# A change to a kernel

A Trainium2 kernel in raw Bass. Each change is traced through the code before it is run; then its result is given, and at the end why.

## The inputs

The reference program's inputs, by name, type and shape:

~~~text
L0_attn_x: float32 [2, 4096, 512]
L0_attn_time_maa_x: float32 [512]
L0_attn_time_maa: float32 [4, 1, 1, 512]
L0_attn_maa_w1: float32 [128, 512]
L0_attn_maa_w2: float32 [4, 32, 512]
L0_attn_decay_w1: float32 [64, 512]
L0_attn_decay_w2: float32 [64, 512]
L0_attn_aaa_w1: float32 [16, 512]
L0_attn_aaa_w2: float32 [16, 512]
L0_attn_kkk_w1: float32 [16, 512]
L0_attn_kkk_w2: float32 [16, 512]
L0_attn_gate_w1: float32 [128, 512]
L0_attn_gate_w2: float32 [128, 512]
L0_attn_ma_w1: float32 [16, 512]
L0_attn_ma_w2: float32 [16, 512]
L0_attn_mk_w1: float32 [16, 512]
L0_attn_mk_w2: float32 [16, 512]
L0_attn_time_decay: float32 [512]
L0_attn_time_faaaa: float32 [512]
L0_attn_time_aaaaa: float32 [512]
L0_attn_time_misc_a: float32 [512]
L0_attn_time_misc_k: float32 [512]
L0_attn_Wr: float32 [512, 512]
L0_attn_Wk: float32 [512, 512]
L0_attn_Wv: float32 [512, 512]
L0_attn_Wo: float32 [512, 512]
L0_attn_ln_w: float32 [512]
L0_attn_ln_b: float32 [512]
L0_ffn_weight_q: int8 [512, 512]
L0_ffn_weight_scale: float32 [512]
L0_ffn_bias: float32 [512]
~~~

## The kernel

This version passes the check below. Parts that the changes do not touch are left out, as marked.

~~~python
from contextlib import ExitStack
import concourse.bass as bass
from concourse import mybir
F32 = mybir.dt.float32
BF16 = mybir.dt.bfloat16
I32 = mybir.dt.int32
ALU = mybir.AluOpType
ACT = mybir.ActivationFunctionType
AX = mybir.AxisListType
P = 128
HS = 32
CHUNK = 32
HALF = CHUNK // 2
TB = 64
DECAY_SCALE = -0.6065306597126334
LN_EPS = 1e-5
GN_EPS = 64e-5
KK_FLOOR = 1e-24
SIG_FLOOR = 2.0 ** -60
SS_SCALE = 2.0 ** 20
LN_SS_SCALE = 20 * 0.6931471805599453
Q_EPS = 1e-6
ROUND = 1.5 * 2.0 ** 23
ONE_WA, ONE_MA, ONE_MK = 80, 112, 48
def count(i, per_tile, k):
    return i * per_tile + k
def rwkv_ffn_kernel(nc, a, out):
    B, T, C = a["x"].shape
    KB = C // P
    QH = P // HS
    NC = TB // CHUNK
    G = KB * B * NC
    GS = KB * B
    TOK = B * TB
    W = KB * TOK
    NT = T // TB
    assert TOK == P and W == 512 and C % P == 0
    with ExitStack() as ctx:
        def sb(name, shape, dt=F32):
            return ctx.enter_context(nc.sbuf_tensor(name, shape, dt))
        def sem(name):
            return ctx.enter_context(nc.semaphore(name))
# ... lines 43 to 53 left out
        AAA, MA, KKK, MK = range(4)
        w_gate2 = sb("w_gate2", [P, C])
        maa_x, faaaa, ln_w, ln_b = (sb(n, [P, KB]) for n in ("maa_x", "faaaa", "ln_w", "ln_b"))
        maa = sb("maa", [P, 4, KB])
        ffn_scale, ffn_bias = sb("ffn_scale", [P, C]), sb("ffn_bias", [P, C])
        ident = sb("ident", [P, P])
        ident_bf = sb("ident_bf", [P, P], BF16)
        ident32 = sb("ident32", [P, HS])
        faaaa_T = sb("faaaa_T", [P, KB, HS])
        mask_b = sb("mask_b", [P, 2, CHUNK])
        mask_k = sb("mask_k", [P, 2, CHUNK])
        mask_half = sb("mask_half", [P, CHUNK])
        ident_half = sb("ident_half", [P, HALF])
        chunk_reset = sb("chunk_reset", [P, W], BF16)
        one_wa, one_k = sb("one_wa", [P, 1]), sb("one_k", [P, 1])
# ... lines 69 to 81 left out
        XWA, XK, XV, XRG = range(4)
# ... lines 83 to 97 left out
        val = sb("val", [P, W])
# ... lines 99 to 103 left out
        def in_spare(groups):
            lo_, hi_ = spare_used[0], spare_used[0] + groups * HS
            assert hi_ <= KB * C * 2
            spare_used[0] = hi_
            return spare[:, lo_:hi_].rearrange("p (g t) -> p g t", t=HS)
        vT = sb("vT", [P, G, HS])
        vT_raw = in_spare(G)
        v_sum = sb("v_sum", [P, G])
        qk = in_spare(G)
        qkT = sb("qkT", [P, G, HS])
        rk = sb("rk", [P, G])
        stacked = sb("stacked", [P, 2, G, 2, HS])
        streamed = sb("streamed", [P, 3, 2, G, CHUNK])
        first = sb("first", [P, G, 4, CHUNK])
        pw = sb("pw", [P, G, 2, CHUNK])
        pt = in_spare(G)
        te = in_spare(G)
        km = spare[:, spare_used[0]:spare_used[0] + 3 * G * CHUNK].rearrange("p (j g t) -> p j g t", j=3, t=CHUNK)
        bt2, kt2 = (in_spare(2 * G).rearrange("p (g h) t -> p g h t", h=2) for _ in range(2))
        tx = sb("tx", [P, G, CHUNK])
# ... lines 124 to 126 left out
        rkv = sb("rkv", [P, W])
# ... lines 128 to 139 left out
        fb = [ctx.enter_context(nc.psum_tensor(f"bank{n}", [P, 512], F32)) for n in range(4)]
        bank_a, bank_b = (ctx.enter_context(nc.psum_tensor(f"bank_{n}", [P, 1024], F32)) for n in "ab")
        MIX_BANK = (1, 3, 2, 0)
# ... lines 143 to 153 left out
         a_lnss, a_rn, a_ew, a_v, a_r) = (
            sem(f"a_{n}") for n in
            "xn carry xT lo hid hg z sig a ma mk k sq lnsig p pinv lnss rn ew v r".split())
        g_rs1, g_xm, g_keep, g_kp, g_kz, g_kkp = (sem(f"g_{n}") for n in "rs1 xm keep kp kz kkp".split())
        (p_sb, p_sk, p_pw, p_t4, p_t, p_rhs, p_u, p_s, p_g) = (
            sem(f"p_{n}") for n in "sb sk pw t4 t rhs u s g".split())
        (v_vraw, v_vsum, v_vT, v_qkT, v_rk, v_blT, v_klT, v_pm, v_km, v_e, v_ptT, v_sums, v_te, v_t4, v_tx,
         v_teT, v_t, v_rhs, v_state, v_rkv) = (
            sem(f"v_{n}") for n in
            "vraw vsum vT qkT rk blT klT pm km e ptT sums te t4 tx teT t rhs state rkv".split())
        a_pw, a_u, a_y, a_g, a_b2, a_k2, a_vT2 = (sem(f"a_{n}") for n in "pw u y g b2 k2 vT2".split())
        g_qk, g_qkf, g_rkv, g_aqs = (sem(f"g_{n}") for n in "qk qkf rkv aqs".split())
        keys_moved, queries_moved = (sem(f"{n}_moved") for n in ("keys", "queries"))
        p_o, p_qT, p_ffn = (sem(f"p_{n}") for n in "o qT ffn".split())
        (v_ysqT, v_yvar, v_yrs, v_z1, v_yg, v_x2, v_st2, v_x2n, v_qs, v_q1, v_q2, v_ffn) = (
            sem(f"v_{n}") for n in "ysqT yvar yrs z1 yg x2 st2 x2n qs q1 q2 ffn".split())
        a_ysq, a_lnv, a_rstd, a_affine, a_qT = (sem(f"a_{n}") for n in "ysq lnv rstd affine qT".split())
        g_z3, g_rs2, g_x2b, g_out = (sem(f"g_{n}") for n in "z3 rs2 x2b out".split())
        x_tiles = a["x"].rearrange("b (n t) c -> n b t c", t=TB)
        out_tiles = out.rearrange("b (n t) c -> n b t c", t=TB)
        def rows(name):
            return a[name].rearrange("(k p) n -> p k n", p=P)
        R1 = a["decay_w1"].shape[1]
        R2 = a["aaa_w1"].shape[1]
        RG = a["maa_w2"].shape[1]
        LIN = 64
# ... lines 180 to 211 left out
        MIX_LOADED = 16 * (len(mix_loads) + len(mix_padded_loads))
        PROJECT_LOADED = 16 * len(project_loads)
        LOADED = 16 * len(other_loads)
        block = ctx.enter_context(nc.Block())
        def quad(h):
            return slice(HS * h, HS * h + HS)
        def two_heads(h):
            return slice(2 * HS * h, 2 * HS * h + 2 * HS)
        def pairs(bank):
            return bank[:].rearrange("p (g j t) -> p g j t", j=2, t=CHUNK)
        RHS, OUT, NEW, SOL = range(4)
        def step_bank(c):
            return (bank_b, bank_a)[c]
        def step_part(c, part):
            return step_bank(c)[:].rearrange("p (g j t) -> p g j t", j=4, t=CHUNK)[:, :, part, :]
        POWERS = 3
        @block.sync
        def _(sp):
            def load_x(i):
                sp.wait_ge(a_xn, count(i, 1, 0))
                for b in range(B):
                    sp.dma_start(xin[b * TB:(b + 1) * TB, :], x_tiles[i, b]).then_inc(x_loaded, 16)
            def load_residual(m):
                sp.wait_ge(stored, count(m, 32, 0))
                sp.wait_ge(g_x2b, count(m, 1, 0))
                sp.wait_ge(v_x2n, count(m, 1, 0))
                for b in range(B):
                    sp.dma_start(xres[b * TB:(b + 1) * TB, :], x_tiles[m, b]).then_inc(res_loaded, 16)
            def store(m):
                sp.wait_ge(g_out, count(m, 1, 1))
                for b in range(B):
                    sp.dma_start(out_tiles[m, b], o_sb[b * TB:(b + 1) * TB, :]).then_inc(stored, 16)
# ... lines 244 to 257 left out
            def move_queries(m):
                sp.wait_ge(g_aqs, count(m, 1, 1))
                sp.wait_ge(p_rhs, count(m, NC, 0))
                for pair in range(2):
                    sp.dma_start(streamed[P // 2:, :, pair], aq_state[two_heads(pair)]).then_inc(queries_moved, 16)
            def move_keys(m):
                sp.wait_ge(v_km, count(m, 1, 1))
                sp.wait_ge(v_klT, count(m, 1, 1))
                sp.wait_ge(p_rhs, count(m, NC, 0))
                for pair in range(2):
                    sp.dma_start(streamed[:P // 2, :, pair], km[two_heads(pair)]).then_inc(keys_moved, 16)
            def tile_step(i, mix=True, project=True, solve=True, finish=True):
                m, n = i - 1, i - 2
                if solve:
                    move_queries(m)
                    move_keys(m)
                if mix and i + 2 < NT:
                    load_x(i + 2)
                if finish:
                    store(n)
                    if n + 1 < NT:
                        load_residual(n + 1)
# ... lines 280 to 289 left out
        def _(pool):
            steps = [0]
            def then(ins):
                steps[0] += 1
                ins.then_inc(pool_const, 1)
                pool.wait_ge(pool_const, steps[0])
            def keep(t, base, per_row, per_col, compare=ALU.is_ge, fill=0.0):
                then(pool.affine_select(out=t, in_=t, compare_op=compare, fill=fill, base=base,
                                        pattern=[[per_col, t.shape[1]]], channel_multiplier=per_row))
# ... lines 299 to 320 left out
                then(pool.memset(ss_shift[:], 0.5 * LN_SS_SCALE))
                then(pool.memset(chunk_reset[:].rearrange("p (g t) -> p g t", t=CHUNK)[:, :, 0:1], 0.0))
                pool.memset(stacked[:], 0.0).then_inc(v_state, 1)
                pool.memset(xT[:, :, :, 0:1], 0.0).then_inc(const_done, 1)
            def masks():
                then(pool.memset(ident32[:], 0.0))
                for t in (mask_b, mask_k, mask_half):
                    then(pool.memset(t[:], 1.0))
                for h in range(QH):
                    q = quad(h)
                    keep(ident32[q, :], 0, 1, -1, ALU.not_equal, 1.0)
                    keep(mask_k[q, 0, :], -1, -1, 1)
                    keep(mask_k[q, 1, :], 0, -1, 1)
                    keep(mask_b[q, 0, :], -1, -1, 1)
                    keep(mask_b[q, 0, HALF:], -HALF, 1, 0)
                    keep(mask_b[q, 1, :], 0, -1, 1)
                    keep(mask_half[q, 0:HALF], HALF - 1, -1, 0)
                    keep(mask_half[q, HALF:], -HALF, 1, 0)
                nc.gpsimd.tensor_tensor(ident_half[:], ident32[:, 0:HALF], ident32[:, HALF:],
                                        ALU.add).then_inc(pool_const, 1)
                steps[0] += 1
                pool.wait_ge(pool_const, steps[0])
                nc.gpsimd.tensor_tensor(first[:, :, 1, HALF:], ident_half[:].unsqueeze(1).to_broadcast([P, G, HALF]),
                                        ident_half[:].unsqueeze(1).to_broadcast([P, G, HALF]),
                                        ALU.mult).then_inc(masks_done, 1)
            def by_chunk(t):
                return t[:].rearrange("p (g t) -> p g t", t=CHUNK)
            def mul(out_, in0, in1):
                return nc.gpsimd.tensor_tensor(out_, in0, in1, ALU.mult)
            def add(out_, in0, in1):
                return nc.gpsimd.tensor_tensor(out_, in0, in1, ALU.add)
            def norm_rstd(i):
                pool.wait_ge(v_st1, count(i, 3, 3))
                nc.gpsimd.tensor_tensor(rs1[:, 1:2], rs1[:, 0:1], minus_half[:], ALU.pow).then_inc(g_rs1, 1)
            def mixed_inputs(i, first, last):
                for n in range(first, last + 1):
                    pool.wait_ge(v_xm, count(i, 4, n + 1))
                    add(xm[n][:], xm[n][:], xT[:, :, :, 1:]).then_inc(g_xm, 1)
            def kept_keys(i):
                pool.wait_ge(v_k, count(i, 1, 0))
                pool.wait_ge(a_a, count(i, 1, 1))
                pool.wait_ge(a_ma, count(i, 1, 1))
                mul(kept[:], ga[:], gma[:]).then_inc(g_keep, 1)
            def undecayed(i):
                pool.wait_ge(a_pinv, count(i, 1, 1))
                mul(kmod[:], by_chunk(kraw), pinv[:, :, 1:]).then_inc(g_kp, 1)
                pool.wait_ge(v_kkn, count(i, 1, 1))
                mul(kkp[:], by_chunk(kk), pinv[:, :, 1:]).then_inc(g_kkp, 1)
                pool.wait_ge(g_kp, count(i, 1, 1))
                pool.wait_ge(a_ew, count(i, 1, 1))
                mul(kmod[:], kmod[:], by_chunk(z)).then_inc(g_kz, 1)
            def bonus(m):
                pool.wait_ge(v_q, count(m, 1, 1))
                mul(qk, aq[:, 1], kt[:]).then_inc(g_qk, 1)
            def weighted_bonus(m):
                pool.wait_ge(v_qkT, count(m, 1, 1))
                by_block = qkT[:].rearrange("p (k n) t -> p k n t", k=KB)
                mul(by_block, by_block, faaaa_T[:].unsqueeze(2).to_broadcast([P, KB, B * NC, HS])).then_inc(g_qkf, 1)
            def bonus_values(m):
                pool.wait_ge(v_rk, count(m, 1, 1))
                mul(qkT[:], vT_raw, rk[:].unsqueeze(2).to_broadcast([P, G, HS])).then_inc(g_rkv, 1)
            def state_queries(m):
                pool.wait_ge(v_q, count(m, 1, 1))
                pool.wait_ge(queries_moved, count(m, 32, 0))
                whole = pinv[:, :, 0:1]
                mul(aq_state[:, 0:2], aq[:], whole.unsqueeze(1).to_broadcast([P, 2, G, CHUNK]))
                mul(aq_state[:, 2], ident32[:].unsqueeze(1).to_broadcast([P, G, HS]),
                    whole.to_broadcast([P, G, HS])).then_inc(g_aqs, 1)
            def add_bonus(n):
                pool.wait_ge(a_affine, count(n, 1, 1))
                add(yc[:], yc[:], rkv[:]).then_inc(g_z3, 1)
            def norm2_rstd(n):
                pool.wait_ge(v_st2, count(n, 3, 3))
                nc.gpsimd.tensor_tensor(rs2[:, 1:2], rs2[:, 0:1], minus_half[:], ALU.pow).then_inc(g_rs2, 1)
            def residual_bias(n):
                add(x2b[:], xres[:], ffn_bias[:]).then_inc(g_x2b, 1)
            def finish_rows(n):
                pool.wait_ge(g_x2b, count(n, 1, 1))
                pool.wait_ge(v_ffn, count(n, 1, 1))
                add(o_sb[:], o_sb[:], x2b[:]).then_inc(g_out, 1)
            def tile_step(i, mix=True, project=True, solve=True, finish=True):
                j, m, n = i + 1, i - 1, i - 2
                if mix:
                    norm_rstd(j)
                if solve:
                    state_queries(m)
                if project:
                    kept_keys(i)
                if solve:
                    bonus(m)
                if finish:
                    add_bonus(n)
                if solve:
                    weighted_bonus(m)
                if project:
                    undecayed(i)
                if solve:
                    bonus_values(m)
                if finish:
                    norm2_rstd(n)
                    residual_bias(n)
                if mix:
                    mixed_inputs(j, XWA, XRG)
                if finish:
                    finish_rows(n)
# ... lines 426 to 430 left out
            pool.wait_ge(loaded, LOADED)
            pool.wait_ge(ffn_done, 2)
            tile_step(1, finish=False)
            for i in range(2, NT - 1):
# ... lines 435 to 439 left out
        def _(act):
            def run(out_, in_, func, **kw):
                return nc.scalar.activation(out_, in_, func, **kw)
            def normalised(i):
                act.wait_ge(v_shift1, count(i, 1, 1))
                act.wait_ge(p_lo, count(i, 1, 0))
                run(xn[:], xin[:], ACT.Identity, scale=rs1[:, 1:2], bias=shift1[:]).then_inc(a_xn, 1)
            def front_transposed(i):
                act.wait_ge(g_xm, count(i, 4, 0))
                act.wait_ge(v_mix, count(i, 1, 0))
                run(xT[:, :, :, 0:1], xT[:, :, :, TB:TB + 1], ACT.Copy).then_inc(a_carry, 1)
                act.wait_ge(a_carry, count(i, 1, 1))
                act.wait_ge(p_xT, count(i, 1, 1))
                run(xT[:, :, :, 1:], fb[3][:].rearrange("p (k b t) -> p k b t", k=KB, b=B),
                    ACT.Copy).then_inc(a_xT, 1)
            def low_rank(i):
                act.wait_ge(p_lo, count(i, 1, 1))
                run(lo[:], fb[3][:, 0:TOK], ACT.Tanh).then_inc(a_lo, 1)
            def hidden(i, n):
                act.wait_ge(p_hid, count(i, 2, n + 1))
                if n == 0:
                    run(hid[0][0:LIN, :], fb[3][0:LIN, 0:TOK], ACT.Tanh)
                    run(hid[0][LIN:, :], fb[3][LIN:, 0:TOK], ACT.Identity, bias=one_wa[LIN:, :]).then_inc(a_hid, 1)
                else:
                    run(hid[1][0:HS, :], fb[2][0:HS, 0:TOK], ACT.Tanh)
                    run(hid[1][HS:, :], fb[2][HS:LIN, 0:TOK], ACT.Identity, bias=one_k[HS:LIN, :]).then_inc(a_hid, 1)
            def gate_hidden(i):
                act.wait_ge(p_hg, count(i, 1, 1))
                run(hid[2][:], fb[1][:, 0:TOK], ACT.Tanh).then_inc(a_hg, 1)
            def keys(i):
                act.wait_ge(p_k, count(i, 1, 1))
                act.wait_ge(g_kp, count(i, 1, 0))
                run(kraw[:], fb[0][:], ACT.Copy, scale=-1.0).then_inc(a_k, 1)
            def decay_gate(i):
                act.wait_ge(p_z, count(i, 1, 1))
                run(z[:], fb[0][:], ACT.Copy).then_inc(a_z, 1)
                run(sig[:], fb[0][:], ACT.Sigmoid).then_inc(a_sig, 1)
            def squares(i):
                act.wait_ge(v_kk, count(i, 1, 1))
                act.wait_ge(v_sqT, count(i, 1, 0))
                if i >= 2:
                    act.wait_ge(v_ysqT, count(i - 2, 1, 1))
                run(sq[:], kk[:], ACT.Square).then_inc(a_sq, 1)
            def a_gate(i):
                act.wait_ge(p_gates, count(i, 1, 1))
                act.wait_ge(v_b, count(i, 1, 0))
                run(ga[:], fb[0][:], ACT.Sigmoid, scale=-1.0).then_inc(a_a, 1)
            def ma_gate(i):
                act.wait_ge(p_gates, count(i, 1, 1))
                run(gma[:], fb[2][:], ACT.Sigmoid, scale=-1.0).then_inc(a_ma, 1)
            def mk_gate(i):
                act.wait_ge(p_gates, count(i, 1, 1))
                run(gmk[:], fb[3][:], ACT.Sigmoid).then_inc(a_mk, 1)
            def log_sigmoid(i):
                act.wait_ge(a_sig, count(i, 1, 1))
                act.wait_ge(v_w, count(i, 1, 0))
                run(lnsig[:], sig[:], ACT.Ln, bias=sig_floor[:]).then_inc(a_lnsig, 1)
            def log_squares(i):
                act.wait_ge(v_ss, count(i, 1, 1))
                run(kss[:], kss[:], ACT.Ln, scale=SS_SCALE).then_inc(a_lnss, 1)
            def exponentials(i):
                act.wait_ge(a_lnss, count(i, 1, 1))
                run(kss[:], kss[:], ACT.Exp, scale=-0.5, bias=ss_shift[:]).then_inc(a_rn, 1)
                act.wait_ge(v_cum, count(i, 1, 1))
                cum_c = cum[:].rearrange("p (g t) -> p g t", t=CHUNK)
                act.wait_ge(g_aqs, count(i, 1, 0))
                run(pinv[:, :, 0:CHUNK], cum_c, ACT.Exp, scale=DECAY_SCALE).then_inc(a_pinv, 1)
                run(pdec[:, :, 0:CHUNK], cum_c, ACT.Exp, scale=-DECAY_SCALE).then_inc(a_p, 1)
            def key_decay(i):
                act.wait_ge(v_wm, count(i, 1, 1))
                run(z[:], z[:], ACT.Exp).then_inc(a_ew, 1)
            def queries(i):
                act.wait_ge(p_r, count(i, 1, 1))
                act.wait_ge(v_q, count(i, 1, 0))
                run(r_raw[:], fb[2][:].rearrange("p (g t) -> p g t", t=CHUNK), ACT.Copy).then_inc(a_r, 1)
            def values(i):
                act.wait_ge(p_v, count(i, 1, 1))
                act.wait_ge(v_vraw, count(i, 1, 0))
                run(val[:], fb[1][:], ACT.Copy).then_inc(a_v, 1)
            def power(m, k):
                act.wait_ge(p_pw, count(m, POWERS, k + 1))
                run(pw[:, :, 0, :], pairs(bank_a)[:, :, 0, :], ACT.Copy).then_inc(a_pw, 1)
            def by_parity(out_, in_):
                run(out_[:, :, 0, :], in_, ACT.Identity, scale=parity[:, 0:1])
                return run(out_[:, :, 1, :], in_, ACT.Identity, scale=parity[:, 1:2])
            def solution(m, c):
                act.wait_ge(p_u, count(m, NC, c + 1))
                by_parity(u2, step_part(c, SOL)).then_inc(a_u, 1)
            def removal_pairs(m):
                act.wait_ge(v_b, count(m, 1, 1))
                act.wait_ge(p_sb, count(m, 1, 0))
                act.wait_ge(keys_moved, count(m, 32, 0))
                by_parity(bt2, bt[:]).then_inc(a_b2, 1)
            def key_pairs(m):
                act.wait_ge(v_k, count(m, 1, 1))
                act.wait_ge(p_sk, count(m, 1, 0))
                by_parity(kt2, kt[:]).then_inc(a_k2, 1)
            def value_pairs(m):
                act.wait_ge(v_vT, count(m, 1, 1))
                act.wait_ge(p_rhs, count(m, NC, 0))
                for pair in range(2):
                    for h in range(2):
                        ins = run(stacked[:P // 2, pair, :, h, :], vT[two_heads(pair)], ACT.Identity,
                                  scale=parity[two_heads(pair), h:h + 1])
                ins.then_inc(a_vT2, 1)
            def outputs(m, c):
                act.wait_ge(v_state, count(m, NC, c + 2))
                act.wait_ge(v_z1, count(m, 1, 0))
                run(y_sb[:].rearrange("p (g c t) -> p g c t", c=NC, t=CHUNK)[:, :, c, :],
                    step_part(c, OUT), ACT.Copy).then_inc(a_y, 1)
            def output_gate(m):
                act.wait_ge(p_g, count(m, 1, 1))
                act.wait_ge(v_yg, count(m, 1, 0))
                run(gate[:], fb[2][:], ACT.Copy).then_inc(a_g, 1)
            def squared_heads(n):
                act.wait_ge(a_y, count(n, NC, NC))
                act.wait_ge(v_ysqT, count(n, 1, 0))
                act.wait_ge(v_sqT, min(count(n + 1, 1, 1), NT))
                run(ysq[:], y_sb[:], ACT.Square).then_inc(a_ysq, 1)
            def exp_tables():
                nc.scalar.preload_act_table_set("natural_log_exp_and_others")
            def log_variance(n):
                act.wait_ge(v_yvar, count(n, 1, 1))
                run(gn_var[:], gn_var[:], ACT.Ln, scale=1.0 / HS, bias=gn_eps[:]).then_inc(a_lnv, 1)
            def inverse_deviation(n):
                act.wait_ge(a_lnv, count(n, 1, 1))
                run(gn_var[:], gn_var[:], ACT.Exp, scale=-0.5).then_inc(a_rstd, 1)
            def head_affine(n):
                act.wait_ge(v_z1, count(n, 1, 1))
                for k in range(KB):
                    c = slice(k * TOK, (k + 1) * TOK)
                    ins = run(yc[:, c], yc[:, c], ACT.Identity, scale=ln_w[:, k:k + 1], bias=ln_b[:, k:k + 1])
                ins.then_inc(a_affine, 1)
            def quantised(n):
                act.wait_ge(p_qT, count(n, 1, 1))
                run(qT[:], fb[1][:].bitcast(BF16)[:, 0:W].rearrange("p (k t) -> p k t", k=KB),
                    ACT.Copy).then_inc(a_qT, 1)
# ... lines 577 to 648 left out
        def _(dve):
            V = nc.vector
            def tt(out_, in0, in1, op):
                return V.tensor_tensor(out_, in0, in1, op)
            def by_chunk(t):
                return t[:].rearrange("p (g t) -> p g t", t=CHUNK)
# ... lines 655 to 662 left out
            def norm_shift(i):
                dve.wait_ge(g_rs1, count(i, 1, 1))
                dve.wait_ge(a_xn, count(i, 1, 0))
                V.scalar_tensor_tensor(shift1[:], mv1[:, 0:1], -1.0, rs1[:, 1:2], ALU.mult,
                                       ALU.mult).then_inc(v_shift1, 1)
# ... lines 668 to 675 left out
            def mixed_inputs(i, first, last):
                for n in range(first, last + 1):
                    dve.wait_ge(p_xm, count(i, 1, 1))
                    g = (1, 2, 3, 0)[n]
                    bank = fb[MIX_BANK[n]]
                    for k in range(KB):
                        ins = V.scalar_tensor_tensor(
                            xm[n][:, k], bank[:, k * TOK:(k + 1) * TOK].rearrange("p (b t) -> p b t", b=B),
                            maa[:, g, k:k + 1], xx[:, k], ALU.add, ALU.mult)
                    ins.then_inc(v_xm, 1)
            def removal_keys(i):
                dve.wait_ge(p_gates, count(i, 1, 1))
                dve.wait_ge(a_k, count(i, 1, 1))
                tt(kk[:], fb[1][:], kraw[:], ALU.subtract).then_inc(v_kk, 1)
            def decay_sums(i):
                dve.wait_ge(a_sig, count(i, 1, 1))
                V.tensor_tensor_scan(cum[:, ::-1], chunk_reset[:], sig[:, ::-1], 0.0, ALU.mult,
                                     ALU.add).then_inc(v_cum, 1)
            def key_norm(i):
                dve.wait_ge(a_sq, count(i, 1, 1))
                V.transpose(by_chunk(rn), by_chunk(sq)).then_inc(v_sqT, 1)
                dve.wait_ge(v_sqT, count(i, 1, 1))
                V.tensor_reduce(kss[:], by_chunk(rn), AX.X, ALU.add).then_inc(v_kss, 1)
                dve.wait_ge(v_kss, count(i, 1, 1))
                V.tensor_scalar(kss[:], kss[:], KK_FLOOR, None, ALU.max).then_inc(v_ss, 1)
            def key_decay(i):
                dve.wait_ge(a_lnsig, count(i, 1, 1))
                tt(z[:], z[:], lnsig[:], ALU.min).then_inc(v_w, 1)
                dve.wait_ge(v_w, count(i, 1, 1))
                dve.wait_ge(a_mk, count(i, 1, 1))
                V.scalar_tensor_tensor(z[:], z[:], -0.5, gmk[:], ALU.add, ALU.mult).then_inc(v_wm, 1)
            def removal_directions(i):
                dve.wait_ge(a_rn, count(i, 1, 1))
                V.transpose(by_chunk(rn), kss[:].unsqueeze(2).to_broadcast([P, G, CHUNK])).then_inc(v_rn, 1)
                dve.wait_ge(v_rn, count(i, 1, 1))
                tt(kk[:], kk[:], rn[:], ALU.mult).then_inc(v_kkn, 1)
            def undecayed(i):
                dve.wait_ge(g_kkp, count(i, 1, 1))
                V.scalar_tensor_tensor(bt[:], by_chunk(ga), -1.0, kkp[:], ALU.add, ALU.mult).then_inc(v_b, 1)
                dve.wait_ge(g_keep, count(i, 1, 1))
                dve.wait_ge(g_kz, count(i, 1, 1))
                V.scalar_tensor_tensor(kt[:], by_chunk(kept), -1.0, kmod[:], ALU.add, ALU.mult).then_inc(v_k, 1)
            def decayed(i):
                dve.wait_ge(v_kkn, count(i, 1, 1))
                dve.wait_ge(a_p, count(i, 1, 1))
                dve.wait_ge(p_sk, count(i, 1, 0))
                dve.wait_ge(g_aqs, count(i, 1, 0))
                dve.wait_ge(g_qk, count(i, 1, 0))
                tt(aq[:, 0], by_chunk(kk), pdec[:, :, 0:CHUNK], ALU.mult).then_inc(v_a, 1)
                dve.wait_ge(a_r, count(i, 1, 1))
                tt(aq[:, 1], r_raw[:], pdec[:, :, 1:], ALU.mult).then_inc(v_q, 1)
            def token_major_values(m):
                dve.wait_ge(a_v, count(m, 1, 1))
                V.transpose(vT_raw, by_chunk(val)).then_inc(v_vraw, 1)
                dve.wait_ge(v_vraw, count(m, 1, 1))
                V.tensor_reduce(v_sum[:], vT_raw, AX.X, ALU.add).then_inc(v_vsum, 1)
                dve.wait_ge(v_vsum, count(m, 1, 1))
                dve.wait_ge(a_vT2, count(m, 1, 0))
                V.scalar_tensor_tensor(vT[:], v_sum[:].unsqueeze(2).to_broadcast([P, G, HS]), -1.0 / HS, vT_raw,
                                       ALU.mult, ALU.add).then_inc(v_vT, 1)
            def token_major_keys(m):
                dve.wait_ge(v_k, count(m, 1, 1))
                dve.wait_ge(p_sk, count(m, 1, 1))
                dve.wait_ge(keys_moved, count(m, 32, 0))
                V.transpose(km[:, 2], kt[:]).then_inc(v_klT, 1)
                V.transpose(first[:, :, 3, :], bt[:]).then_inc(v_blT, 1)
# ... lines 742 to 749 left out
            def scores_k(m):
                dve.wait_ge(p_sk, count(m, 1, 1))
                dve.wait_ge(keys_moved, count(m, 32, 0))
                tt(km[:, 0:2].rearrange("p j g t -> p g j t"), pairs(bank_b), mask_k[:].unsqueeze(1).to_broadcast([P, G, 2, CHUNK]),
                   ALU.mult).then_inc(v_km, 1)
            def power(m, k):
                dve.wait_ge(p_pw, count(m, POWERS, k + 1))
                dve.wait_ge(a_pw, count(m, POWERS, k + 1))
                V.transpose(pt, pairs(bank_a)[:, :, 0, :]).then_inc(v_ptT, 1)
                before = first if k == 0 else pw
                tt(pw[:, :, 1, :], pairs(bank_a)[:, :, 1, :], before[:, :, 1, :], ALU.add).then_inc(v_sums, 1)
            def half_inverse(m):
# ... lines 762 to 769 left out
                tt(tx[:].rearrange("p g (a t) -> p g a t", a=2),
                   pw[:, :, 1, HALF:].unsqueeze(2).to_broadcast([P, G, 2, HALF]),
                   mask_half[:].rearrange("p (a t) -> p a t", a=2).unsqueeze(1).to_broadcast([P, G, 2, HALF]),
                   ALU.mult).then_inc(v_tx, 1)
            def inverse(m):
                dve.wait_ge(p_t, count(m, 1, 1))
                dve.wait_ge(v_tx, count(m, 1, 1))
                tt(tx[:, :, HALF:], bank_a[:, 0:G * HALF].rearrange("p (g t) -> p g t", t=HALF), tx[:, :, HALF:],
                   ALU.add).then_inc(v_t, 1)
            def right_hand_sides(m, c):
                dve.wait_ge(p_rhs, count(m, NC, c + 1))
                V.transpose(rhs_sb[:], step_part(c, RHS)).then_inc(v_rhs, 1)
            def update_state(m, c):
                dve.wait_ge(p_s, count(m, NC, c + 1))
                for h in range(QH):
                    to = stacked[quad(2 + h % 2), h // 2, :, h % 2, :].rearrange("p (g c) t -> p g c t", c=NC)
                    ins = V.transpose(to[:, :, 1 - c, :], step_part(c, NEW)[quad(h)])
                ins.then_inc(v_state, 1)
            def bonus_sums(m):
                dve.wait_ge(g_qkf, count(m, 1, 1))
                V.tensor_reduce(rk[:], qkT[:], AX.X, ALU.add).then_inc(v_rk, 1)
            def bonus_rows(m):
                dve.wait_ge(g_qk, count(m, 1, 1))
                V.transpose(qkT[:], qk).then_inc(v_qkT, 1)
            def bonus(m):
                dve.wait_ge(g_rkv, count(m, 1, 1))
                dve.wait_ge(g_z3, count(m, 1, 0))
                V.transpose(by_chunk(rkv), qkT[:]).then_inc(v_rkv, 1)
            def head_variance(n):
                dve.wait_ge(a_ysq, count(n, 1, 1))
                V.transpose(by_chunk(gn_rstd), by_chunk(ysq)).then_inc(v_ysqT, 1)
                dve.wait_ge(v_ysqT, count(n, 1, 1))
                V.tensor_reduce(gn_var[:], by_chunk(gn_rstd), AX.X, ALU.add).then_inc(v_yvar, 1)
            def head_norm(n):
                dve.wait_ge(a_rstd, count(n, 1, 1))
                V.transpose(by_chunk(gn_rstd), gn_var[:].unsqueeze(2).to_broadcast([P, G, CHUNK])).then_inc(v_yrs, 1)
                dve.wait_ge(v_yrs, count(n, 1, 1))
                tt(yc[:], y_sb[:], gn_rstd[:], ALU.mult).then_inc(v_z1, 1)
            def gate_heads(n):
                dve.wait_ge(g_z3, count(n, 1, 1))
                dve.wait_ge(a_g, count(n, 1, 1))
                tt(yc[:], yc[:], gate[:], ALU.mult).then_inc(v_yg, 1)
            def residual(n):
                dve.wait_ge(p_o, count(n, 1, 1))
                dve.wait_ge(res_loaded, count(n, 32, 32))
                tt(xres[:], fb[0][:], xres[:], ALU.add).then_inc(v_x2, 1)
                dve.wait_ge(v_x2, count(n, 1, 1))
                V.bn_stats(bn2[:], xres[:]).then_inc(v_st2, 1)
                dve.wait_ge(v_st2, count(n, 3, 1))
                V.memset(rs2[:], 0.0)
                V.bn_aggr(mv2[:], bn2[:]).then_inc(v_st2, 1)
                dve.wait_ge(v_st2, count(n, 3, 2))
                V.tensor_scalar(rs2[:, 0:1], mv2[:, 1:2], LN_EPS, None, ALU.add).then_inc(v_st2, 1)
# ... lines 823 to 831 left out
            def quantised_rows(n):
                dve.wait_ge(v_qs, count(n, 3, 3))
                V.tensor_scalar(x2n[:], x2n[:], qs[:, 2:3], ROUND, ALU.mult, ALU.add).then_inc(v_q1, 1)
                dve.wait_ge(v_q1, count(n, 1, 1))
                V.tensor_scalar(q_bf[:], x2n[:], ROUND, 127.0, ALU.subtract, ALU.min).then_inc(v_q2, 1)
            def feed_forward(n):
                dve.wait_ge(p_ffn, count(n, 1, 1))
                V.scalar_tensor_tensor(o_sb[:], fb[1][:], qs[:, 1:2], ffn_scale[:], ALU.mult,
                                       ALU.mult).then_inc(v_ffn, 1)
            def tile_step(i, mix=True, project=True, solve=True, finish=True):
# ... lines 842 to 858 left out
                    token_major_keys(m)
                if finish:
                    head_norm(n)
                if solve:
                    power(m, 1)
                    scores_k(m)
                if finish:
                    gate_heads(n)
                if project:
                    decay_sums(i)
                if solve:
                    bonus_rows(m)
                    power(m, 2)
                if project:
                    key_decay(i)
                if mix:
                    shift_mix(j)
                if solve:
                    half_inverse(m)
                    inverse(m)
                if project:
                    removal_directions(i)
                if solve:
                    right_hand_sides(m, 0)
                    bonus_sums(m)
                if finish:
                    residual(n)
                if solve:
                    update_state(m, 0)
                if finish:
                    quantiser(n)
                if solve:
                    right_hand_sides(m, 1)
                if finish:
                    quantised_rows(n)
                if mix:
                    mixed_inputs(j, XWA, XWA)
                    mixed_inputs(j, XK, XV)
                if solve:
                    bonus(m)
                if mix:
                    mixed_inputs(j, XRG, XRG)
                if project:
                    undecayed(i)
                if solve:
                    update_state(m, 1)
# ... lines 905 to 910 left out
            tile_step(-1, project=False, solve=False, finish=False)
            tile_step(0, solve=False, finish=False)
            dve.wait_ge(loaded, LOADED)
            V.tensor_copy(w_ffn[:], w_ffn_int[:, :, :, 0]).then_inc(ffn_done, 1)
            dve.wait_ge(ffn_done, 1)
            V.memset(te, 0.0)
            V.transpose(faaaa_T[:], faaaa[:].unsqueeze(2).to_broadcast([P, KB, HS])).then_inc(ffn_done, 1)
            dve.wait_ge(masks_done, 1)
            tile_step(1, finish=False)
            for i in range(2, NT - 1):
                tile_step(i)
            tile_step(NT - 1, mix=False)
            tile_step(NT, mix=False, project=False)
            tile_step(NT + 1, mix=False, project=False, solve=False)
        @block.tensor
        def _(pe):
            mm = nc.tensor.matmul
            def full(bank, weights, x, blocks, n=TOK):
                for o in blocks:
                    for k in range(KB):
                        ins = mm(bank[:, o * n:(o + 1) * n], weights[:, k, o * P:(o + 1) * P],
                                 x[:, k].rearrange("p b t -> p (b t)"), start=(k == 0), stop=(k == KB - 1))
                return ins
            def second(bank, weights, hidden, blocks):
                for o in blocks:
                    ins = mm(bank[:, o * TOK:(o + 1) * TOK], weights[:, o * P:(o + 1) * P], hidden[:],
                             start=True, stop=True)
                return ins
            def systems(groups):
                return [(n, g, quad(h)) for n, g in groups for h in range(QH)]
            ALL = systems([(g, g) for g in range(G)])
            def head_pairs(groups):
                return [(n, g, two_heads(h)) for n, g in groups for h in range(QH // 2)]
            def step_systems(c):
                return systems([(j, j * NC + c) for j in range(GS)])
            def step_pairs(c):
                return head_pairs([(j, j * NC + c) for j in range(GS)])
            def both(t):
                return t.rearrange("p h t -> p (h t)")
            def transposed_input(i):
                pe.wait_ge(a_xn, count(i, 1, 1))
                pe.wait_ge(a_mk, count(i, 1, 0))
                for k in range(KB):
                    ins = nc.tensor.transpose(fb[3][:, k * TOK:(k + 1) * TOK], xn[:, k * P:(k + 1) * P], ident[:])
                ins.then_inc(p_xT, 1)
            def low_rank(i):
                pe.wait_ge(v_mix, count(i, 1, 1))
                full(fb[3], w_maa1, mix, [0]).then_inc(p_lo, 1)
            def mixed_inputs(i):
                pe.wait_ge(a_lo, count(i, 1, 1))
                pe.wait_ge(a_hg, count(i, 1, 0))
                pe.wait_ge(a_r, count(i, 1, 0))
                pe.wait_ge(a_sig, count(i, 1, 0))
                if i >= 2:
                    pe.wait_ge(a_g, count(i - 2, 1, 1))
                if i >= 3:
                    pe.wait_ge(v_x2, count(i - 3, 1, 1))
                for o in range(KB):
                    for n in (XWA, XK, XV, XRG):
                        g = quad((1, 2, 3, 0)[n])
                        ins = mm(fb[MIX_BANK[n]][:, o * TOK:(o + 1) * TOK], w_maa2[g, o * P:(o + 1) * P], lo[g, :],
                                 start=True, stop=True)
                ins.then_inc(p_xm, 1)
            def hidden(i, n):
                x, w = ((xm[XWA], w_hwa), (xm[XK], w_hk))[n]
                pe.wait_ge(g_xm, count(i, 4, n + 1))
                pe.wait_ge(v_xm, count(i, 4, n + 2))
                full(fb[(3, 2)[n]], w, x, [0]).then_inc(p_hid, 1)
            def keys(i, blocks):
                if blocks[0] == 0:
                    pe.wait_ge(g_xm, count(i, 4, XK + 1))
                    pe.wait_ge(v_xm, count(i, 4, XRG + 1))
                ins = full(fb[0], w_k, xm[XK], blocks)
                if blocks[-1] == KB - 1:
                    ins.then_inc(p_k, 1)
# ... lines 986 to 999 left out
            def decay_gate(i):
                pe.wait_ge(a_a, count(i, 1, 1))
                second(fb[0], w_dec2, hid[0], range(KB)).then_inc(p_z, 1)
            def queries(i, blocks):
                if blocks[0] == 0:
                    pe.wait_ge(g_xm, count(i, 4, XRG + 1))
                    pe.wait_ge(a_ma, count(i, 1, 1))
                ins = full(fb[2], w_r, xm[XRG], blocks)
                if blocks[-1] == KB - 1:
                    ins.then_inc(p_r, 1)
            def gate_hidden(i):
                pe.wait_ge(a_v, count(i, 1, 1))
                full(fb[1], w_gate1, xm[XRG], [0]).then_inc(p_hg, 1)
            def values(i, blocks):
                if blocks[0] == 0:
                    pe.wait_ge(g_xm, count(i, 4, XV + 1))
                    pe.wait_ge(v_kk, count(i, 1, 1))
                ins = full(fb[1], w_v, xm[XV], blocks)
                if blocks[-1] == KB - 1:
                    ins.then_inc(p_v, 1)
            def output_gate(m):
                pe.wait_ge(a_hg, count(m, 1, 1))
                pe.wait_ge(a_r, min(count(m + 1, 1, 1), NT))
                second(fb[2], w_gate2, hid[2], range(KB)).then_inc(p_g, 1)
            def scores(bank, keys_):
                for n, g, q in head_pairs([(g, g) for g in range(G)]):
                    ins = mm(bank[q, 64 * n:64 * n + 64], both(keys_[q, g]),
                             aq[q, :, g], start=True, stop=True)
                return ins
            def scores_b(m):
                pe.wait_ge(v_q, count(m, 1, 1))
                pe.wait_ge(a_b2, count(m, 1, 1))
                pe.wait_ge(a_y, count(m, NC, 0))
                scores(bank_a, bt2).then_inc(p_sb, 1)
            def scores_k(m):
                pe.wait_ge(a_k2, count(m, 1, 1))
                scores(bank_b, kt2).then_inc(p_sk, 1)
            def power(m, k):
                if k == 0:
                    pe.wait_ge(v_e, count(m, 1, 1))
                else:
                    pe.wait_ge(v_sums, count(m, POWERS, k))
                pe.wait_ge(v_ptT, count(m, POWERS + 1, k + 1))
                source = first if k == 0 else pw
                for n, g, q in ALL:
                    ins = mm(bank_a[q, 64 * n:64 * n + 64], pt[q, g, :],
                             source[q, g, 0:2].rearrange("p j t -> p (j t)"), start=True, stop=True)
                ins.then_inc(p_pw, 1)
            def half_inverse(m):
                pe.wait_ge(v_sums, count(m, POWERS, POWERS))
                pe.wait_ge(v_ptT, count(m, POWERS + 1, POWERS + 1))
                for n, g, q in ALL:
                    ins = mm(bank_a[q, CHUNK * n:CHUNK * (n + 1)], pt[q, g, :], pw[q, g, 1, :], start=True, stop=True)
                ins.then_inc(p_t4, 1)
            def inverse(m):
                pe.wait_ge(v_teT, count(m, 1, 1))
                pe.wait_ge(v_t4, count(m, 1, 1))
                for n, g, q in ALL:
                    ins = mm(bank_a[q, HALF * n:HALF * (n + 1)], pt[q, g, :], pw[q, g, 1, HALF:], start=True, stop=True)
                ins.then_inc(p_t, 1)
# ... lines 1060 to 1109 left out
            def feed_forward(n):
                pe.wait_ge(a_qT, count(n, 1, 1))
                for k in range(KB):
                    ins = mm(fb[1][:], qT[:, k, :], w_ffn[:, k, :], start=(k == 0), stop=(k == KB - 1))
                ins.then_inc(p_ffn, 1)
            def tile_step(i, mix=True, project=True, solve=True, finish=True):
# ... lines 1116 to 1125 left out
                    power(m, 0)
                if project:
                    queries(i, [0])
                    values(i, [0])
                    decay_gate(i)
                if solve:
                    power(m, 1)
                if project:
                    queries(i, [1])
                    values(i, [1])
                    values(i, [2])
                    values(i, [3])
                    queries(i, [2])
# ... lines 1139 to 1179 left out
            pe.wait_ge(const_done, 1)
            pe.wait_ge(mix_loaded, MIX_LOADED)
            tile_step(-1, project=False, solve=False, finish=False)
            pe.wait_ge(project_loaded, PROJECT_LOADED)
            tile_step(0, solve=False, finish=False)
            pe.wait_ge(loaded, LOADED)
            pe.wait_ge(ffn_done, 1)
            tile_step(1, finish=False)
            for i in range(2, NT - 1):
                tile_step(i)
            tile_step(NT - 1, mix=False)
            tile_step(NT, mix=False, project=False)
            tile_step(NT + 1, mix=False, project=False, solve=False)
def kernel(**inputs):
# ... lines 1194 to 1196 left out
    def turned(v):
        return np.ascontiguousarray(np.asarray(v).T)
    def by_channel(v):
        v = np.asarray(v)
        v = v.reshape(*v.shape[:-1], v.shape[-1] // P, P)
        return np.ascontiguousarray(np.moveaxis(v, -1, 0))
# ... lines 1203 to 1217 left out
    for n, v in laid.items():
        arrays[f"in_{n}"] = v
        args[n] = nc.dram_tensor(f"in_{n}", v.shape, mybir.dt.from_np(v.dtype), kind="ExternalInput").ap()
    out = nc.dram_tensor("out", laid["x"].shape, F32, kind="ExternalOutput").ap()
# ... lines 1222 to 1225 left out
~~~

## The check

Each version is built for the chip and then run in the instruction-level simulator with its race detector on. The run must end, and the outputs must be finite and agree with the reference within bounds. A version can fail by a data race, a semaphore race, a deadlock, NaN or inf, wrong values, a read of memory that it has not written, or a refusal by the build. The simulator fills memory that was never written with NaN and refuses most reads of bytes that still belong to an earlier tile.

## Change 1, to the kernel above

~~~diff
--- before.py
+++ after.py
@@ -59,7 +59,7 @@
         ident = sb("ident", [P, P])
         ident_bf = sb("ident_bf", [P, P], BF16)
         ident32 = sb("ident32", [P, HS])
-        faaaa_T = sb("faaaa_T", [P, KB, HS])
+        w_bonus = sb("w_bonus", [P, KB, P])
         mask_b = sb("mask_b", [P, 2, CHUNK])
         mask_k = sb("mask_k", [P, 2, CHUNK])
         mask_half = sb("mask_half", [P, CHUNK])
@@ -110,8 +110,6 @@
         vT_raw = in_spare(G)
         v_sum = sb("v_sum", [P, G])
         qk = in_spare(G)
-        qkT = sb("qkT", [P, G, HS])
-        rk = sb("rk", [P, G])
         stacked = sb("stacked", [P, 2, G, 2, HS])
         streamed = sb("streamed", [P, 3, 2, G, CHUNK])
         first = sb("first", [P, G, 4, CHUNK])
@@ -157,12 +155,12 @@
         g_rs1, g_xm, g_keep, g_kp, g_kz, g_kkp = (sem(f"g_{n}") for n in "rs1 xm keep kp kz kkp".split())
         (p_sb, p_sk, p_pw, p_t4, p_t, p_rhs, p_u, p_s, p_g) = (
             sem(f"p_{n}") for n in "sb sk pw t4 t rhs u s g".split())
-        (v_vraw, v_vsum, v_vT, v_qkT, v_rk, v_blT, v_klT, v_pm, v_km, v_e, v_ptT, v_sums, v_te, v_t4, v_tx,
+        (v_vraw, v_vsum, v_vT, v_blT, v_klT, v_pm, v_km, v_e, v_ptT, v_sums, v_te, v_t4, v_tx,
          v_teT, v_t, v_rhs, v_state, v_rkv) = (
             sem(f"v_{n}") for n in
-            "vraw vsum vT qkT rk blT klT pm km e ptT sums te t4 tx teT t rhs state rkv".split())
+            "vraw vsum vT blT klT pm km e ptT sums te t4 tx teT t rhs state rkv".split())
         a_pw, a_u, a_y, a_g, a_b2, a_k2, a_vT2 = (sem(f"a_{n}") for n in "pw u y g b2 k2 vT2".split())
-        g_qk, g_qkf, g_rkv, g_aqs = (sem(f"g_{n}") for n in "qk qkf rkv aqs".split())
+        g_qk, g_aqs, p_bonus = sem("g_qk"), sem("g_aqs"), sem("p_bonus")
         keys_moved, queries_moved = (sem(f"{n}_moved") for n in ("keys", "queries"))
         p_o, p_qT, p_ffn = (sem(f"p_{n}") for n in "o qT ffn".split())
         (v_ysqT, v_yvar, v_yrs, v_z1, v_yg, v_x2, v_st2, v_x2n, v_qs, v_q1, v_q2, v_ffn) = (
@@ -324,6 +322,9 @@
                 pool.memset(xT[:, :, :, 0:1], 0.0).then_inc(const_done, 1)
             def masks():
                 then(pool.memset(ident32[:], 0.0))
+                then(pool.memset(w_bonus[:], 0.0))
+                for h in range(QH):
+                    then(pool.memset(w_bonus[quad(h), :, quad(h)], 1.0))
                 for t in (mask_b, mask_k, mask_half):
                     then(pool.memset(t[:], 1.0))
                 for h in range(QH):
@@ -371,14 +372,9 @@
                 mul(kmod[:], kmod[:], by_chunk(z)).then_inc(g_kz, 1)
             def bonus(m):
                 pool.wait_ge(v_q, count(m, 1, 1))
+                pool.wait_ge(v_k, count(m, 1, 1))
+                pool.wait_ge(p_bonus, count(m, 1, 0))
                 mul(qk, aq[:, 1], kt[:]).then_inc(g_qk, 1)
-            def weighted_bonus(m):
-                pool.wait_ge(v_qkT, count(m, 1, 1))
-                by_block = qkT[:].rearrange("p (k n) t -> p k n t", k=KB)
-                mul(by_block, by_block, faaaa_T[:].unsqueeze(2).to_broadcast([P, KB, B * NC, HS])).then_inc(g_qkf, 1)
-            def bonus_values(m):
-                pool.wait_ge(v_rk, count(m, 1, 1))
-                mul(qkT[:], vT_raw, rk[:].unsqueeze(2).to_broadcast([P, G, HS])).then_inc(g_rkv, 1)
             def state_queries(m):
                 pool.wait_ge(v_q, count(m, 1, 1))
                 pool.wait_ge(queries_moved, count(m, 32, 0))
@@ -393,6 +389,7 @@
                 pool.wait_ge(v_st2, count(n, 3, 3))
                 nc.gpsimd.tensor_tensor(rs2[:, 1:2], rs2[:, 0:1], minus_half[:], ALU.pow).then_inc(g_rs2, 1)
             def residual_bias(n):
+                pool.wait_ge(v_x2, count(n, 1, 1))
                 add(x2b[:], xres[:], ffn_bias[:]).then_inc(g_x2b, 1)
             def finish_rows(n):
                 pool.wait_ge(g_x2b, count(n, 1, 1))
@@ -410,12 +407,8 @@
                     bonus(m)
                 if finish:
                     add_bonus(n)
-                if solve:
-                    weighted_bonus(m)
                 if project:
                     undecayed(i)
-                if solve:
-                    bonus_values(m)
                 if finish:
                     norm2_rstd(n)
                     residual_bias(n)
@@ -465,6 +458,7 @@
                     run(hid[1][HS:, :], fb[2][HS:LIN, 0:TOK], ACT.Identity, bias=one_k[HS:LIN, :]).then_inc(a_hid, 1)
             def gate_hidden(i):
                 act.wait_ge(p_hg, count(i, 1, 1))
+                act.wait_ge(p_g, count(i, 1, 0))
                 run(hid[2][:], fb[1][:, 0:TOK], ACT.Tanh).then_inc(a_hg, 1)
             def keys(i):
                 act.wait_ge(p_k, count(i, 1, 1))
@@ -515,6 +509,7 @@
             def values(i):
                 act.wait_ge(p_v, count(i, 1, 1))
                 act.wait_ge(v_vraw, count(i, 1, 0))
+                act.wait_ge(v_rkv, count(i, 1, 0))
                 run(val[:], fb[1][:], ACT.Copy).then_inc(a_v, 1)
             def power(m, k):
                 act.wait_ge(p_pw, count(m, POWERS, k + 1))
@@ -714,6 +709,7 @@
                 V.scalar_tensor_tensor(bt[:], by_chunk(ga), -1.0, kkp[:], ALU.add, ALU.mult).then_inc(v_b, 1)
                 dve.wait_ge(g_keep, count(i, 1, 1))
                 dve.wait_ge(g_kz, count(i, 1, 1))
+                dve.wait_ge(g_qk, count(i, 1, 0))
                 V.scalar_tensor_tensor(kt[:], by_chunk(kept), -1.0, kmod[:], ALU.add, ALU.mult).then_inc(v_k, 1)
             def decayed(i):
                 dve.wait_ge(v_kkn, count(i, 1, 1))
@@ -785,16 +781,11 @@
                     to = stacked[quad(2 + h % 2), h // 2, :, h % 2, :].rearrange("p (g c) t -> p g c t", c=NC)
                     ins = V.transpose(to[:, :, 1 - c, :], step_part(c, NEW)[quad(h)])
                 ins.then_inc(v_state, 1)
-            def bonus_sums(m):
-                dve.wait_ge(g_qkf, count(m, 1, 1))
-                V.tensor_reduce(rk[:], qkT[:], AX.X, ALU.add).then_inc(v_rk, 1)
-            def bonus_rows(m):
-                dve.wait_ge(g_qk, count(m, 1, 1))
-                V.transpose(qkT[:], qk).then_inc(v_qkT, 1)
             def bonus(m):
-                dve.wait_ge(g_rkv, count(m, 1, 1))
+                dve.wait_ge(p_bonus, count(m, 1, 1))
+                dve.wait_ge(a_v, count(m, 1, 1))
                 dve.wait_ge(g_z3, count(m, 1, 0))
-                V.transpose(by_chunk(rkv), qkT[:]).then_inc(v_rkv, 1)
+                tt(rkv[:], fb[3][:], val[:], ALU.mult).then_inc(v_rkv, 1)
             def head_variance(n):
                 dve.wait_ge(a_ysq, count(n, 1, 1))
                 V.transpose(by_chunk(gn_rstd), by_chunk(ysq)).then_inc(v_ysqT, 1)
@@ -862,12 +853,12 @@
                 if solve:
                     power(m, 1)
                     scores_k(m)
+                    bonus(m)
                 if finish:
                     gate_heads(n)
                 if project:
                     decay_sums(i)
                 if solve:
-                    bonus_rows(m)
                     power(m, 2)
                 if project:
                     key_decay(i)
@@ -880,7 +871,6 @@
                     removal_directions(i)
                 if solve:
                     right_hand_sides(m, 0)
-                    bonus_sums(m)
                 if finish:
                     residual(n)
                 if solve:
@@ -894,8 +884,6 @@
                 if mix:
                     mixed_inputs(j, XWA, XWA)
                     mixed_inputs(j, XK, XV)
-                if solve:
-                    bonus(m)
                 if mix:
                     mixed_inputs(j, XRG, XRG)
                 if project:
@@ -914,8 +902,10 @@
             V.tensor_copy(w_ffn[:], w_ffn_int[:, :, :, 0]).then_inc(ffn_done, 1)
             dve.wait_ge(ffn_done, 1)
             V.memset(te, 0.0)
-            V.transpose(faaaa_T[:], faaaa[:].unsqueeze(2).to_broadcast([P, KB, HS])).then_inc(ffn_done, 1)
             dve.wait_ge(masks_done, 1)
+            for k in range(KB):
+                ins = V.tensor_scalar(w_bonus[:, k], w_bonus[:, k], faaaa[:, k:k + 1], None, ALU.mult)
+            ins.then_inc(ffn_done, 1)
             tile_step(1, finish=False)
             for i in range(2, NT - 1):
                 tile_step(i)
@@ -950,6 +940,8 @@
             def transposed_input(i):
                 pe.wait_ge(a_xn, count(i, 1, 1))
                 pe.wait_ge(a_mk, count(i, 1, 0))
+                if i >= 2:
+                    pe.wait_ge(v_rkv, count(i - 2, 1, 1))
                 for k in range(KB):
                     ins = nc.tensor.transpose(fb[3][:, k * TOK:(k + 1) * TOK], xn[:, k * P:(k + 1) * P], ident[:])
                 ins.then_inc(p_xT, 1)
@@ -1021,6 +1013,13 @@
                 pe.wait_ge(a_hg, count(m, 1, 1))
                 pe.wait_ge(a_r, min(count(m + 1, 1, 1), NT))
                 second(fb[2], w_gate2, hid[2], range(KB)).then_inc(p_g, 1)
+            def bonus(m):
+                pe.wait_ge(g_qk, count(m, 1, 1))
+                pe.wait_ge(a_mk, min(count(m + 1, 1, 1), NT))
+                for k in range(KB):
+                    ins = mm(fb[3][:, k * TOK:(k + 1) * TOK], w_bonus[:, k],
+                             qk[:, k * B * NC:(k + 1) * B * NC].rearrange("p g t -> p (g t)"), start=True, stop=True)
+                ins.then_inc(p_bonus, 1)
             def scores(bank, keys_):
                 for n, g, q in head_pairs([(g, g) for g in range(G)]):
                     ins = mm(bank[q, 64 * n:64 * n + 64], both(keys_[q, g]),
@@ -1129,6 +1128,7 @@
                     values(i, [0])
                     decay_gate(i)
                 if solve:
+                    bonus(m)
                     power(m, 1)
                 if project:
                     queries(i, [1])
@@ -1183,7 +1183,7 @@
             pe.wait_ge(project_loaded, PROJECT_LOADED)
             tile_step(0, solve=False, finish=False)
             pe.wait_ge(loaded, LOADED)
-            pe.wait_ge(ffn_done, 1)
+            pe.wait_ge(ffn_done, 2)
             tile_step(1, finish=False)
             for i in range(2, NT - 1):
                 tile_step(i)
~~~

### Trace

1. The hunks in order.
   - `faaaa_T` (512 B per partition) becomes `w_bonus` `[P, KB, P]` (2048 B).
   - `qkT` (2048 B) and `rk` (64 B) go.
   - Semaphores `v_qkT`, `v_rk`, `g_qkf`, `g_rkv` go; `p_bonus` comes.
   - Pool `masks` fills `w_bonus`. Pool `bonus` gains waits on `v_k` and `p_bonus`. `weighted_bonus` and `bonus_values` go. `residual_bias` gains `v_x2`.
   - ACT `gate_hidden` gains `p_g`; ACT `values` gains `v_rkv`.
   - DVE `undecayed` gains `g_qk`. `bonus_rows` and `bonus_sums` go. `bonus` reads `fb[3]` and `val`, and moves up behind `scores_k`.
   - The start-up scaling of `w_bonus` on DVE replaces the `faaaa_T` transpose.
   - PE `transposed_input` gains `v_rkv`; PE `bonus` is new and writes `fb[3]` before `power(m, 1)`; PE start-up waits for `ffn_done` 2.

2. Arithmetic. KB = 4, B*NC = 4, G = 16. `w_bonus[quad(h), :, quad(h)]` is set to 1, then row c of block k is multiplied by `faaaa[:, k:k + 1]`. A matmul gives `lhsT.T @ rhs`, so output row p, token t holds the sum of faaaa[c]·qk[c, t] over c in p's head. The old path transposed 32×32 blocks, weighted by channel, summed, multiplied the raw transposed values and transposed back. The new product with `val` gives the same quantity on the same partition. `qk[:, 4k:4k+4]` is 128 columns, ordered (b, chunk, t), which matches `rkv`'s `(k b t)`. The values agree.

3. Legality. Both matmul operands are F32 with 128 partitions; each output is 128 columns, and all four fill one 2 KiB bank. Every matmul has `start=True` on its own columns and no later accumulation, so clearing written-bits for the bank harms nothing. The DVE product has one PSUM input, `fb[3]`, within the limit of one that the Trainium skill's PSUM page gives. Space shrinks by 576 B.

4. First writes of `w_bonus`. Pool's memsets go through `then`, each waited on through `pool_const` before `masks_done`. DVE runs `dve.wait_ge(masks_done, 1)` and, earlier, `dve.wait_ge(loaded, LOADED)`, then four `tensor_scalar`, the last incrementing `ffn_done` to 2. PE waits for 2 before `tile_step(1)`. Does Pool wait for `ffn_done` 2 before running `masks`? Nothing stands between `pool.wait_ge(ffn_done, 2)` and `tile_step(1)`, and DVE needed `masks_done` before its own tile 1, so the call belongs to the left-out lines ahead. No start-up cycle is visible. Both `ffn_done` increments come from DVE in order.

5. `fb[3]` ownership. At tile i, m = i-1. Gates of tile i use `fb[3]`, and `mk_gate` drains it. PE `bonus(m)` waits `a_mk` for min(i+1, NT): tile 1 waits for 2, a middle tile 5 for 6, tile NT for NT. The next writer is `transposed_input(j)` with j = i+1, waiting `v_rkv` for count(j-2,1,1) = m+1. For j = 2 that is 1, raised by `bonus(0)`. So PE write, DVE read and the next PE write are ordered. No other printed function touches `fb[3]` between them; the output projection's result is read from `fb[0]`, and the feed-forward from `fb[1]`.

6. `qk`. Pool writes, PE reads. Pool waits `p_bonus` for m before overwriting, so PE's read of tile m-1 is finished. PE waits `g_qk` for m+1. It lies in the spare area, first used by Pool after `ffn_done`. Ordered.

7. `kt` and `aq`. Pool `bonus(m)` reads `kt`; the removed waits used to order DVE's next `kt` write indirectly. The new `dve.wait_ge(g_qk, count(i, 1, 0))` is i = m+1, exactly tile m's product. `decayed(i)` has the same wait for `aq[:, 1]`. The added `v_k` wait covers the read-after-write.

8. `val`. DVE `bonus(m)` now reads it late, one tile after ACT wrote it. ACT `values(i)` waits `v_rkv` for i, which tile m's bonus reaches; for i = 0 it is 0. DVE holds `a_v` for m+1. Closed both ways.

9. `rkv`. It is written after `g_z3` reaches m, that is after `add_bonus(m-1)`. `add_bonus(n)` reads `rkv` after `a_affine`, which follows `v_z1` from `head_norm(n)`, one tile later on DVE than `bonus(n)`. Closed.

10. Other users of the removed waits. Pool used to wait for `v_qkT` and `v_rk`. `kept` and `kmod` writes still follow `v_k` in `kept_keys`. `residual_bias` needs the finished `xres`: `v_st2` in `norm2_rstd` and now `v_x2` give it. `x2b` is overwritten after `v_x2(n)`, which needs `res_loaded(n)`, whose load follows `store(n-1)` and its `g_out` wait on SP. DVE no longer waits for `g_rkv`, yet its `undecayed` still waits `g_kkp`, `g_keep`, `g_kz`. `vT_raw` is now a DVE-only buffer, with semaphore waits between its writer and readers.

11. Can DVE stall forever at its new `bonus(m)`? `p_bonus` precedes PE `power(m, 1)`, whose result DVE has already consumed. `g_z3` at m is the value `gate_heads(n)` asks for immediately afterwards. No new DVE dependency there.

12. Can PE stall at `bonus(m)`? It needs `g_qk(m)`: Pool must pass `norm_rstd(j)`, `state_queries(m)` and `kept_keys(i)`. The last needs `a_a` and `a_ma`, which PE itself requires just before, for `decay_gate` and `queries(i, [0])`. `norm_rstd(j)` needs DVE's statistics of j, which must precede the printed `shift_mix(j)` and are not among the lines after `head_norm`, so they come earlier than `power(m, 1)`. It also needs `a_mk(i)`, a Sigmoid waiting on the same `p_gates` as the two other gates. ACT's `tile_step` is left out, so its place cannot be read.

13. Can ACT stall at `values(i)`? It needs DVE `bonus(m)`, so ACT `power(m, 1)`, the exponentials behind `head_norm(n)` and `head_affine(n)` must precede it on ACT. `p_v` itself rises only after PE `power(m, 1)` and values blocks 1 to 3, so a late place is natural. The printed lines show no reversal. Moving DVE `bonus` in front of `gate_heads` shortens this chain. `gate_hidden(i)` waiting `p_g` for i protects `hid[2]`; the old version also had to finish `output_gate(m)` before that overwrite.

14. Can PE reach `transposed_input(j)` before `bonus(m)`? It needs `a_mk(i)` and feeds `shift_mix(j)`, which DVE runs after `power(m, 2)`. The printed PE part holds no such call before `bonus(m)`; the rest is left out.

15. Weighing. No race, wrong value, illegal operand or unwritten read appears. The riskiest new access is DVE's read of `fb[3]` between two users of that bank, closed by `a_mk` in front and `v_rkv` in `transposed_input`. What remains is a deadlock through the unseen ACT order around `values(i)` or `mk_gate(i)`. The forecast is a pass.

Verdict before the run: it passes the check (chance of passing: 77 in 100).

### Result

The version passed the check.

## Why change 1 passed

A near version deadlocked:

~~~text
DeadlockException: Deadlock detected!
simulate(): machine quiescent with 41 timeline(s) still parked — deadlock:
  core 0 I-110: parked on SemWait { wait: SyncWait { sync_type: semaphore, id: 201, ant_name: Some("g_aqs"), wait_mode: sem_ge_imm, wait_value: Some(2), wait_reg: None }, receive_overhead_ns: 0 }
  core 0 I-11115: parked on SemWait { wait: SyncWait { sync_type: semaphore, id: 141, ant_name: Some("a_xT"), wait_mode: sem_ge_imm, wait_value: Some(3), wait_reg: None }, receive_overhead_ns: 7 }
[cut]
~~~

From that version to this one:

~~~diff
--- before.py
+++ after.py
@@ -854,4 +854,5 @@
                     power(m, 1)
                     scores_k(m)
+                    bonus(m)
                 if finish:
                     gate_heads(n)
@@ -884,6 +885,4 @@
                     mixed_inputs(j, XWA, XWA)
                     mixed_inputs(j, XK, XV)
-                if solve:
-                    bonus(m)
                 if mix:
                     mixed_inputs(j, XRG, XRG)
~~~

The riskiest new edge is the PE wait `pe.wait_ge(v_rkv, count(i - 2, 1, 1))` in `transposed_input`. It keeps `fb[3]` from being overwritten before DVE has multiplied it by `val`. Because of it, the input transpose of tile j waits for DVE `bonus(m)`, m = j - 2. DVE must therefore reach `bonus(m)` before anything on its queue that depends on that transpose. The version guarantees this by calling `bonus(m)` right after `scores_k(m)`, ahead of `shift_mix(j)` and `mixed_inputs(j, XWA, XWA)`.

The near version called it after `mixed_inputs(j, XK, XV)`. At tile 1, j = 2 and m = 0. `transposed_input(2)` waits for `v_rkv` 1, which only `bonus(0)` raises. `bonus(0)` sits behind DVE waits for `p_xm`, which need `a_lo`, `p_lo`, `v_mix` and that same transpose.

The message shows a wait for `a_xT` 3, which is count(2, 1, 1): the copy that follows `transposed_input(2)`. Its waiter is likely `shift_mix(2)`, whose body is left out. The wait for `g_aqs` 2 fits SP's `move_queries(1)` and is likely only a consequence. The rule comes from the code: an engine's stream stops at its own unmet wait.

On a chip. No chip run of this version is shown, and a pass in the simulator leaves that open.

The trace in hindsight. The forecast was right. Step 5 recorded the new `v_rkv` edge as bank protection, and step 11 checked the early `bonus(m)` on DVE. Step 14 came nearest to the cycle: it noted that the transpose "feeds `shift_mix(j)`, which DVE runs after `power(m, 2)`", but asked only about PE's order. It did not say that DVE `bonus(m)` must come before `shift_mix(j)`, the point on which the near version failed.



Steps 12, 13 and 14 rested in part on left-out order: ACT's `tile_step`, the DVE statistics behind `v_st1` and much of PE's `tile_step`. Step 4 placed the `masks` call in left-out lines. The pass settles for the simulator the deadlock doubts about `values(i)`, `mk_gate(i)` and `norm_rstd(j)`.

To carry over. When a PSUM bank gets a new user and the bank's next writer must wait for that user's reader, follow the writer's results forward: on the reader's own engine, the read must stand before every instruction that needs those results.
